# A change to a kernel

A Trainium2 kernel in raw Bass. Each change is traced through the code before it is run; then its result is given, and at the end why.

## The inputs

From the reference program:

~~~python
kernel_name = 'mk_recurrent_d2_jaxref_r8_cbd5b3'
~~~

The reference program's inputs, by name, type and shape:

~~~text
L0_attn_hidden_states: float32 [2, 1024, 128]
L0_attn_Wq: float32 [128, 128]
L0_attn_bq: float32 [128]
L0_attn_Wk: float32 [128, 128]
L0_attn_bk: float32 [128]
L0_attn_Wv: float32 [128, 128]
L0_attn_bv: float32 [128]
L0_attn_Wo: float32 [128, 128]
L0_attn_bo: float32 [128]
L0_attn_rel_emb: float32 [257, 8]
L0_attn_M: float32 [16, 8, 8]
L0_attn_z: float32 [16, 8]
L0_attn_gate_alpha: float32 []
L0_ffn_gate_w: float32 [32, 128]
L0_ffn_gate_bias: float32 [32]
L0_ffn_w_gate: float32 [32, 64, 128]
L0_ffn_w_up: float32 [32, 64, 128]
L0_ffn_w_down: float32 [32, 128, 64]
L0_ffn_sh_gate: float32 [128, 128]
L0_ffn_sh_up: float32 [128, 128]
L0_ffn_sh_down: float32 [128, 128]
L1_attn_Wqkv: float32 [128, 384]
L1_attn_Wproj: float32 [128, 128]
L1_attn_lambda_q1: float32 [64]
L1_attn_lambda_k1: float32 [64]
L1_attn_lambda_q2: float32 [64]
L1_attn_lambda_k2: float32 [64]
L1_ffn_Wqkv: float32 [6, 128, 3072]
L1_ffn_q_scale: float32 [6, 64]
L1_ffn_k_scale: float32 [6, 64]
L1_ffn_Wo: float32 [6, 1024, 128]
L1_ffn_ln_g: float32 [6, 128]
L1_ffn_ln_b: float32 [6, 128]
L1_ffn_W1: float32 [6, 128, 682]
L1_ffn_b1: float32 [6, 682]
L1_ffn_W2: float32 [6, 341, 128]
L1_ffn_b2: float32 [6, 128]
~~~

## The kernel

This version passes the check below. Parts that the changes do not touch are left out, as marked.

~~~python
from contextlib import ExitStack
import concourse.bass as bass
from concourse import mybir
F32 = mybir.dt.float32
BF16 = mybir.dt.bfloat16
ALU = mybir.AluOpType
ACT = mybir.ActivationFunctionType
AX = mybir.AxisListType
P = 128
B, S, D = 2, 1024, 128
T = B * S
NT = T // P
CH = 512
# ... lines 14 to 17 left out
HD = 8
# ... lines 19 to 52 left out
    def ps(self, name, shape, dt=F32):
# ... lines 54 to 65 left out
        ps = st.ps("turned", [P, 8, CH])
# ... lines 67 to 127 left out
def stage_project0(nc, d, xnT, qT, vaug, relmax):
    with Stage(nc, "proj0") as st:
# ... lines 130 to 135 left out
        ones = st.sb("ones", [P, S], BF16)
        ps = st.ps("qkv", [P, 8, CH])
# ... lines 138 to 142 left out
        def _(sp):
# ... lines 144 to 149 left out
            for v in range(3):
                sp.dma_start(d["kp"][v, 0:B * H0, KROWS, :], ones[0:B * H0, :]).then_inc(stored, 16)
                sp.dma_start(d["kp"][v, B * H0:, :, :].rearrange("h r s -> (h r) s"),
                             ones[0:2 * (KROWS + 1), :]).then_inc(stored, 16)
# ... lines 154 to 189 left out
        def _(dve):
            link = Chain(dve, chain)
            dve.memset(ones[:], 1.0).then_inc(ones_ready, 1)
# ... lines 193 to 216 left out
def stage_max0(nc, d, ident, qT, relmax):
    NH = B * H0
    with Stage(nc, "max0") as st:
# ... lines 220 to 226 left out
        ps = st.ps("scores", [P, 4, 2 * CH])
        loaded = [st.sem("loaded0"), st.sem("loaded1")]
        zeroed, scored, maxed = st.sem("zeroed"), st.sem("scored"), st.sem("maxed")
        sel_loaded, bound_ready, rows, rows_out = (st.sem("sel_loaded"), st.sem("bound_ready"), st.sem("rows"),
# ... lines 231 to 254 left out
        def _(pe):
# ... lines 256 to 268 left out
            for u in range(ST):
                out = ps[0:NH, 0, u * P:(u + 1) * P]
                pe.matmul(out, mcol[:, u, :], ident[:], start=True, stop=False)
                for b in range(B):
                    cols = slice(b * S + u * P, b * S + (u + 1) * P)
                    pe.matmul(out, relsel[:, 0, b, :], qpos[:, cols], start=False, stop=False)
                    mm = pe.matmul(out, relsel[:, 1, b, :], qneg[:, cols], start=False, stop=(b == B - 1))
                if u % 4 == 3:
                    mm.then_inc(rows, 1)
        @block.scalar
        def _(act):
            for c in range(2):
                act.wait_ge(rows, c + 1)
# ... lines 282 to 303 left out
def stage_attend0(nc, d, vaug):
# ... lines 305 to 310 left out
    with Stage(nc, "att0") as st:
# ... lines 312 to 318 left out
        pr = st.sb("pr", [P, 4, S])
        vh = st.sb("vh", [P, 2, ST, VW])
        ob = st.sb("ob", [P, 2, CH])
        ps = st.ps("ps", [P, 8, CH])
# ... lines 323 to 367 left out
        def _(pool):
# ... lines 369 to 371 left out
            pool.memset(pr[:], 0.0)
# ... lines 373 to 380 left out
        def _(pe):
# ... lines 382 to 391 left out
            def pv(slot, m, n):
                pe.wait_ge(exp_done, n + 3)
                for J in (2 * m, 2 * m + 1):
                    for c in range(2):
                        quad = 32 * (2 * (J % 2) + c)
                        mm = pe.matmul(ps[quad:quad + VW, 6 + slot, :], vh[:, slot, J, :],
                                       pr[:, J % 4, c * CH:(c + 1) * CH], start=(m == 0), stop=(m == ST // 2 - 1),
                                       skip_group_check=True, tile_position=(0, quad))
# ... lines 400 to 435 left out
        def _(act):
# ... lines 437 to 439 left out
            with act.Fori(0, NG) as g:
# ... lines 441 to 445 left out
                with act.Fori(0, G) as h:
                    for J in range(ST):
# ... lines 448 to 450 left out
                        act.activation(pr[:, J % 4, :],
# ... lines 452 to 495 left out
def stage_combine0(nc, d, qT, sT):
    with Stage(nc, "comb0") as st:
# ... lines 498 to 503 left out
        ps = st.ps("ps", [P, 8, CH])
        weights, sums, chain = st.sem("weights"), st.sem("sums"), st.sem("chain")
# ... lines 506 to 510 left out
        def _(sp):
            for dst, src in ((wo, d["woT"]), (bo, d["bo"]), (mrep, d["mrep"]), (z, d["z"]), (blk, d["headblk"])):
                sp.dma_start(dst[:], src).then_inc(weights, 16)
            sp.dma_start(gate[:, 0:1], d["alpha"].partition_broadcast(P)).then_inc(weights, 16)
            for quad in range(2):
                for b in range(B):
                    rows = d["o0"][1 + b * H0:1 + (b + 1) * H0, quad, :, :]
                    sp.dma_start(num[:, quad, b * S:(b + 1) * S], rows[:, 0:HD, :]).then_inc(sums, 16)
                    sp.dma_start(den[:, quad, b * S:(b + 1) * S],
                                 rows[:, HD:HD + 1, :].broadcast_to((H0, HD, S))).then_inc(sums, 16)
        @block.scalar
        def _(act):
            act.wait_ge(weights, 16 * 6)
# ... lines 524 to 541 left out
        def _(dve):
# ... lines 543 to 545 left out
            dve.wait_ge(weights, 16 * 6)
# ... lines 547 to 579 left out
        ps = st.ps("ps", [P, CH])
# ... lines 581 to 643 left out
def stage_experts(nc, d, xnT, sT, xT):
    NP = E_ // 2
    with Stage(nc, "moe") as st:
# ... lines 647 to 650 left out
        ps = st.ps("ps", [P, 4, CH])
# ... lines 652 to 681 left out
        def _(pe):
# ... lines 683 to 688 left out
            def down(slot, c, k, first=False):
                pe.wait_ge(h_scaled, k + 1)
                pe.matmul(acc[:, c, :], w[:, slot, 2, :], h[:, c % 2, :], start=first, stop=False,
                          skip_group_check=True).then_inc(down_done, 1)
# ... lines 693 to 735 left out
        def _(dve):
# ... lines 737 to 749 left out
            for c in range(NC):
                cols = slice(c * CH, (c + 1) * CH)
# ... lines 752 to 773 left out
def stage_masks(nc, d, ident, identb, negmask):
    with Stage(nc, "masks") as st:
        m = st.sb("m", [P, 2, P])
        ones = st.sb("ones", [P, S], BF16)
# ... lines 778 to 780 left out
        def _(sp):
            sp.dma_start(m[:], d["negmask"]).then_inc(loaded, 16)
            sp.wait_ge(ready, 1)
            sp.dma_start(d["ones1"], ones[0:1, :]).then_inc(stored, 16)
            for h in range(2):
                sp.dma_start(d["k1"][:, :, B * NK1 + h, :].rearrange("v e s -> (v e) s"), ones[0:3 * HD, :]
                             ).then_inc(stored, 16)
            for h in range(2 * QPK):
                sp.dma_start(d["q1"][:, :, B * NQ1 + h, :].rearrange("v e s -> (v e) s"), ones[0:3 * HD, :]
# ... lines 790 to 792 left out
        def _(dve):
            dve.memset(ones[:], 1.0).then_inc(ready, 1)
# ... lines 795 to 797 left out
def stage_project1(nc, d, xnT, vaug):
    with Stage(nc, "proj1") as st:
# ... lines 800 to 803 left out
        ps = st.ps("ps", [P, 6, CH])
# ... lines 805 to 860 left out
        def _(act):
# ... lines 862 to 865 left out
            for j, rows in enumerate((P, P, NV)):
                for c in range(NC):
                    act.wait_ge(mm_done, k + 1)
                    act.copy(r0[0:rows, j, c * CH:(c + 1) * CH], ps[0:rows, k % 6, :]).then_inc(mm_used, 1)
# ... lines 870 to 878 left out
        def _(dve):
            link = Chain(dve, chain)
            dve.memset(vaug[:], 1.0).then_inc(ones_ready, 1)
            for j, rows in enumerate((P, P, NV)):
                dve.wait_ge(mm_used, NC * (j + 1))
                split_parts(link, dve, r0[0:rows, j, :], parts[0:rows, j, 0, :], parts[0:rows, j, 1, :],
                            parts[0:rows, j, 2, :], r1[0:rows, :], r2[0:rows, :])
                dve.sem_inc(split_done, 1)
NLOADS = 3 + 4
def load_packed(eng, dst, src, parts, signal):
    blk = n = 0
    while blk < NPACK:
# ... lines 891 to 893 left out
        rows = dst[blk * HD:end * HD]
        eng.dma_start(rows, src[parts[blk]:parts[blk] + end - blk]).then_inc(signal, 16)
# ... lines 896 to 901 left out
PRU = 8
OROW = QPK
# ... lines 904 to 933 left out
def max_steps():
    full = [("full", p, u) for u in range(4, ST) for p in range(PAIRS)]
    diag = [("diag", None, i) for i in range(4)]
    rest = [("ones", None, 0)] + [("twos", None, u) for u in (2, 6)] + [("threes", p, u) for u in (3, 7)
# ... lines 938 to 949 left out
def stage_attention1(nc, d, vaug, ident, identb, negmask):
    NKH = B * NK1
    NB = KROWS + 1
    with Stage(nc, "attn1") as st:
# ... lines 954 to 960 left out
        pr = st.sb("pr", [P, PRU, 2, CH])
        vh = st.sb("vh", [P, 2, ST, VW])
        ob = st.sb("ob", [P, 2, CH])
        ps = st.ps("ps", [P, 8, CH])
# ... lines 965 to 975 left out
        halves = (slice(0, 64), slice(64, 128))
# ... lines 977 to 1025 left out
        def _(pool):
# ... lines 1027 to 1038 left out
            pool.memset(pr[:], 0.0)
# ... lines 1040 to 1059 left out
        def _(pe):
# ... lines 1061 to 1070 left out
            def max_step(kv, slot, i, first=False):
# ... lines 1072 to 1088 left out
                for half in range(2):
                    bank = ps[:, MAXB + (pos + half) % RING, :]
                    rows = halves[half]
                    if kind != "diag":
                        claim(kv, pos + half, first)
                    queries = lambda p, u: qt[rows, slot, p, place(u), :]
                    keys = lambda lo, hi: kh[rows, slot, lo * P:hi * P]
                    if kind == "diag":
                        for b in range(4):
                            mm = pe.matmul(bank[:, b * P:(b + 1) * P], queries(b // 2, 2 * u + b % 2),
                                           keys(2 * u + b % 2, 2 * u + b % 2 + 1), start=False, stop=True,
                                           skip_group_check=True)
                    elif kind == "full":
                        mm = pe.matmul(bank, queries(p, u), keys(0, 4), start=True, stop=True)
                    elif kind == "ones":
# ... lines 1104 to 1114 left out
            def qk(kv, slot, a):
# ... lines 1116 to 1120 left out
                for J, c, at in hidden_parts(a):
                    for e in range(2):
                        pe.matmul(ps[:, 2 * (a % 2) + e, at:at + P], identb[:], negmask[:, 0, :], start=first, stop=True,
                                  skip_group_check=True)
                    first = False
                for J, c, at in PAIR_UNITS[a % 11]:
                    tiles = later_tiles(J, c)
                    for e in range(2):
                        rows = halves[e]
                        mm = pe.matmul(ps[:, 2 * (a % 2) + e, at:at + tiles * P], kh[rows, slot, J * P:(J + 1) * P],
                                       qt[rows, slot, p, 4 * c + 4 - tiles:4 * c + 4, :].rearrange("p u k -> p (u k)"),
                                       start=first, stop=True, skip_group_check=True)
                mm.then_inc(qk_done, 1)
            def pv(kv, slot, g):
# ... lines 1135 to 1140 left out
                for i in PV_UNITS[g % PIECES]:
                    unit = (UNITS * slot + 11 * (g // PIECES) + i) % PRU
                    for J, c, at in PAIR_UNITS[i]:
                        tiles = later_tiles(J, c)
                        for e in range(2):
                            quad = 32 * (2 * e + c)
                            mm = pe.matmul(ps[quad:quad + VW, OUT, (4 - tiles) * P:CH], vh[:, slot % 2, J, :],
                                           pr[:, unit, e, at:at + tiles * P], start=(J == 0), stop=(J == ST - 2 + c),
                                           skip_group_check=True, tile_position=(0, quad))
# ... lines 1150 to 1178 left out
        def _(act):
# ... lines 1180 to 1191 left out
            with act.Fori(0, NKH // 4) as i:
                for s in range(4):
                    kv = 4 * i + s
                    for a in range(UNITS):
                        J, c, at = PAIR_UNITS[a % 11][-1]
                        width = at + later_tiles(J, c) * P
# ... lines 1198 to 1201 left out
                        act.activation(pr[:, (UNITS * s + a) % PRU, :, 0:width],
                                       ps[:, 2 * (a % 2):2 * (a % 2) + 2, 0:width], ACT.Exp, scale=SCALE
# ... lines 1204 to 1212 left out
        def _(dve):
            def reduce_step(kv, slot, i):
# ... lines 1215 to 1217 left out
                for half in range(2):
                    pos = STEP_POS[i] + half
                    bank = ps[:, MAXB + pos % RING, :]
                    heads = slice(2 * half, 2 * half + 2)
# ... lines 1222 to 1227 left out
                    elif kind == "ones":
# ... lines 1229 to 1261 left out
def stage_combine1(nc, d, sT):
    with Stage(nc, "comb1") as st:
# ... lines 1264 to 1268 left out
        ps = st.ps("ps", [P, 4, CH])
        ps2 = st.ps("ps2", [P, 4, CH])
        weights, chain, mixed, y_done, y_copied = (st.sem("weights"), st.sem("chain"), st.sem("mixed"),
# ... lines 1272 to 1276 left out
        def _(sp):
            sp.dma_start(wp[:], d["wproj"]).then_inc(weights, 16)
            for j in range(4):
                sp.dma_start(lam[:, j, :], d["lam"][j].partition_broadcast(P)).then_inc(weights, 16)
            for j in range(2):
                for b in range(B):
                    rows = d["o1"][OROW + b * NQ1:OROW + (b + 1) * NQ1].rearrange("(n j) r s -> j n r s", j=2)[j]
                    sp.dma_start(num[j][:, b * S:(b + 1) * S], rows[:, 0:HD, :]).then_inc(sums[j], 16)
                    sp.dma_start(den[j][:, b * S:(b + 1) * S],
                                 rows[:, HD:HD + 1, :].broadcast_to((NQ1 // 2, HD, S))).then_inc(sums[j], 16)
# ... lines 1287 to 1294 left out
        def _(pe):
            pe.wait_ge(weights, 16 * 5)
            pe.wait_ge(mixed, 4)
            for b in range(B):
                for t in range(ST):
                    rows = num[1][:, b * S + t * P:b * S + (t + 1) * P]
                    mm = pe.matmul(ps[:, 2 * b + t // 4, (t % 4) * P:(t % 4 + 1) * P], rows, wp[:],
# ... lines 1302 to 1310 left out
        def _(dve):
            link = Chain(dve, chain)
            dve.wait_ge(weights, 16 * 5)
# ... lines 1314 to 1334 left out
                                ).then_inc(y_copied, 1)
DEPTH = 6
DH = 64
WIN = 32
GI = 341
GT = (P, P, GI - 2 * P)
QK_SCALE = 8.0
HH = 8
HC = HH * DH
NPAIR = HH // 2
QT = 96
NQT = 11
NTT = S // P
XW = WIN + S + WIN
OUTS = 6
C_G, C_B, C_B2, C_A, C_GATE, NCOL = 0, 1, 2, 3, 6, 9
PROJ_AT = {1: 3, 2: 4, 3: 5, 5: 6, 6: 7}
PROJ_NEXT_AT = {8: 0, 9: 1, 10: 2}
TURN_AT = {0: 1, 1: 2, 3: 3, 4: 4, 5: 5, 7: 6, 8: 7}
TURN_NEXT_AT = {10: 0}
OUT_AT = {3: 0, 5: 1, 7: 2, 9: 3}
def out_width(e):
    return 2 * QT if e < OUTS - 1 else S - (NQT - 1) * QT
def value_parts(t):
    parts = []
    for q in range(NQT):
        lo, hi = max(q * QT - WIN, t * P), min(q * QT + QT, (t + 1) * P)
        if hi > lo:
            parts.append((q, lo - t * P, lo - (q * QT - WIN), hi - lo))
    return parts
def tiled_count(n, t):
    each = sum(len(value_parts(u)) for u in range(t % 2, NTT, 2))
    return each * n + sum(len(value_parts(u)) for u in range(t % 2, t + 1, 2))
def tile_width(t):
    return min(QT, S - t * QT)
def stage_transformer(nc, d, ident, identb, yT):
    with Stage(nc, "tr") as st:
        xs = st.sb("xs", [P, B, XW])
        w = st.sb("w", [P, 2, 3 * HC + NPAIR * P])
        w1 = st.sb("w1", [P, 2 * GI])
        w2 = st.sb("w2", [P, 3, P])
        cols_all = st.sb("cols_all", [P, DEPTH, NCOL])
        col = st.sb("col", [P, NCOL])
        rope = st.sb("rope", [P, 4, NTT, DH])
        scales = st.sb("scales", [P, DEPTH, 4, DH])
        tab = st.sb("tab", [P, 4, NTT, DH])
        mean = st.sb("mean", [P, P])
        ones = st.sb("ones", [P, DH])
        eps = st.sb("eps", [P, 1])
        ln256 = st.sb("ln256", [P, 1])
        floor = st.sb("floor", [P, 2])
        band32 = st.sb("band32", [P, 2, NPAIR * QT])
        band = st.sb("band", [P, 2, NPAIR * QT], BF16)
        sq = st.sb("sq", [P, 2, HC])
        t12 = st.sb("t12", [P, 2, 2, 2, HC])
        ss = st.sb("ss", [P, 2, 2 * HH])
        rn = st.sb("rn", [P, 2, 2 * HH])
        nq = st.sb("nq", [P, 2, 2, HC])
        qT = st.sb("qT", [P, NPAIR, S])
        kT = st.sb("kT", [P, NPAIR, XW])
        va = st.sb("va", [P, 2, HC])
        v = st.sb("v", [P, NQT, HC])
        pr = st.sb("pr", [P, 2, 2, NPAIR * QT])
        rd = st.sb("rd", [P, NPAIR * QT])
        o = st.sb("o", [P, NPAIR, 4 * QT])
        xf = st.sb("xf", [P, 2, CH])
        xc = st.sb("xc", [P, 2, CH])
        sqf = st.sb("sqf", [P, 2, CH])
        rstd = st.sb("rstd", [P, 2, CH])
        xn = st.sb("xn", [P, 2, CH])
        gl = st.sb("gl", [P, 3, CH])
        hid = st.sb("hid", [P, 3, CH])
        ps = st.ps("ps", [P, 8, CH])
        S_ = st.sem
        loaded_const, const_ready, chain = S_("loaded_const"), S_("const_ready"), S_("chain")
        w_loaded = [S_("w_loaded0"), S_("w_loaded1")]
        ffn_loaded, xs_ready, tab_ready = S_("ffn_loaded"), S_("xs_ready"), S_("tab_ready")
        projected, sq_done, rope_done = S_("projected"), S_("sq_done"), S_("rope_done")
        ss_ready, rn_over, rn_log, rn_ready = S_("ss_ready"), S_("rn_over"), S_("rn_log"), S_("rn_ready")
        summed, nq_ready, turned, qk_ready = S_("summed"), S_("nq_ready"), S_("turned"), S_("qk_ready")
        scores_done, exp_done = S_("scores_done"), S_("exp_done")
        v_done, v_copied = S_("v_done"), S_("v_copied")
        v_tiled = [S_("v_tiled0"), S_("v_tiled1")]
        den_done, num_done, rd_log, rd_ready, o_ready = (S_("den_done"), S_("num_done"), S_("rd_log"),
                                                         S_("rd_ready"), S_("o_ready"))
        out_done, x_added = S_("out_done"), S_("x_added")
        xf_ready, mean_done, centered, squared = S_("xf_ready"), S_("mean_done"), S_("centered"), S_("squared")
        var_done, rstd_log, rstd_done = S_("var_done"), S_("rstd_log"), S_("rstd_done")
        scaled, normed = S_("scaled"), S_("normed")
        up_done, gelu_done, h_ready = S_("up_done"), S_("gelu_done"), S_("h_ready")
# ... lines 1425 to 1430 stand in the diff
        def layers(eng, run):
            run(0, 0, 0, first=True)
            with eng.Fori(0, DEPTH - 1) as L:
                for j in (1, 2, 3):
                    run(4 * L + j, L, j)
                run(4 * L + 4, L + 1, 0)
            for j in (1, 2, 3):
                run(4 * (DEPTH - 1) + j, DEPTH - 1, j, last=(j == 3))
        @block.sync
        def _(sp):
            sp.dma_start(rope[:], d["rope"]).then_inc(loaded_const, 16)
            sp.dma_start(scales[:].rearrange("p l k e -> p (l k e)"),
                         d["qk_scales"].partition_broadcast(P)).then_inc(loaded_const, 16)
            sp.dma_start(cols_all[:], d["col"].rearrange("l p a -> p l a")).then_inc(loaded_const, 16)
            sp.dma_start(band32[:], d["band"]).then_inc(loaded_const, 16)
            def load_half(L, h):
                sp.dma_start(w[:, h, :], d["w_half"][bass.ds(2 * L + h, 1)].rearrange("o p a -> (o p) a")
                             ).then_inc(w_loaded[h], 16)
            def load_ffn(L):
                sp.dma_start(w1[:], d["w1"][bass.ds(L, 1)].rearrange("o p a -> (o p) a")).then_inc(ffn_loaded, 16)
                sp.dma_start(w2[:], d["w2"][bass.ds(L, 1)].rearrange("o p a b -> (o p) a b")
                             ).then_inc(ffn_loaded, 16)
            def tile_values(n, t):
                sp.wait_ge(v_copied, NTT * n + t + 1)
                for q, src, dst, rows in value_parts(t):
                    sp.dma_start(v[dst:dst + rows, q, :], va[src:src + rows, t % 2, :]).then_inc(v_tiled[t % 2], 16)
            def run(n, L, j, first=False, last=False):
                if first:
                    for t in range(3):
                        tile_values(0, t)
                for s in range(NQT):
                    if s == 2 and ((j == 2 and not (isinstance(L, int) and L == DEPTH - 1)) or (j == 0 and not first)):
                        sp.wait_ge(out_done, OUTS * n)
                        load_half(L + 1 if j == 2 else L, 0 if j == 2 else 1)
                    if s == 6 and j == 0 and not first:
                        sp.wait_ge(down_done, 4 * L)
                        load_ffn(L)
                    if s in PROJ_AT:
                        tile_values(n, PROJ_AT[s])
                    if s in PROJ_NEXT_AT and not last:
                        tile_values(n + 1, PROJ_NEXT_AT[s])
            load_half(0, 0)
            load_half(0, 1)
            load_ffn(0)
            sp.wait_ge(const_ready, 2)
            layers(sp, run)
            for t in (NTT - 2, NTT - 1):
                sp.wait_ge(v_tiled[t % 2], 16 * tiled_count(4 * DEPTH - 1, t))
            for h in range(2):
                sp.wait_ge(w_loaded[h], 16 * DEPTH)
            sp.wait_ge(ffn_loaded, 32 * DEPTH)
        @block.tensor
        def _(pe):
            free = [None, None]
            def take(x):
                if free[x] is not None:
                    at_least(pe, *free[x])
            def scores(n, s):
                width = tile_width(s)
                at_least(pe, exp_done, NQT * n + s)
                tile = (QT * s + width - 1) // P
                pe.wait_ge(qk_ready, 2 * (NTT * n + tile) + 2)
                for e in range(2):
                    pe.matmul(ps[:, SC0 + e, 0:NPAIR * QT], identb[:], band[:, 1 if s == 0 else 0, :], start=True,
                              stop=True)
                for p in range(NPAIR):
                    for e in range(2):
                        rows = slice(e * DH, (e + 1) * DH)
                        mm = pe.matmul(ps[:, SC0 + e, p * QT:p * QT + width], kT[rows, p, s * QT:s * QT + P],
                                       qT[rows, p, s * QT:s * QT + width], start=False, stop=True,
                                       skip_group_check=True)
                mm.then_inc(scores_done, 1)
            def project(n, L, j, t):
                h, b = j // 2, j % 2
                g = NTT * n + t
                if t == 0 and b == 0:
                    pe.wait_ge(w_loaded[h], 16 * L + 16)
                if h == 0 and t % 4 == 0:
                    pe.wait_ge(xs_ready, 4 * L + 2 * b + t // 4 + 1)
                for i in range(2):
                    at_least(pe, rope_done, 2 * g - 1 + i)
                    pe.matmul(ps[:, PQ + i, :], xs[:, b, WIN + t * P:WIN + (t + 1) * P],
                              w[:, h, i * HC:(i + 1) * HC], start=True, stop=True).then_inc(projected, 1)
            def values(n, j, t):
                h, b = j // 2, j % 2
                g = NTT * n + t
                take(0)
                pe.matmul(ps[:, X0, :], xs[:, b, WIN + t * P:WIN + (t + 1) * P], w[:, h, 2 * HC:3 * HC], start=True,
                          stop=True).then_inc(v_done, 1)
                free[0] = (v_copied, g + 1)
            def weigh(n, j, s):
                a = NQT * n + s
                width = tile_width(s)
# ... lines 1524 to 1532 stand in the diff
                    pe.wait_ge(v_tiled[u % 2], 16 * tiled_count(n, u))
                for p in range(NPAIR):
                    for e in range(2):
                        head = 2 * p + e
                        mm = pe.matmul(ps[e * DH:(e + 1) * DH, NUM, p * QT:p * QT + width],
                                       v[:, s, head * DH:(head + 1) * DH], pr[:, slot, e, p * QT:p * QT + width],
                                       start=True, stop=True, tile_position=(0, e * DH), skip_group_check=True)
                mm.then_inc(num_done, 1)
            def turn(n, t):
                g = NTT * n + t
                for i, x in ((0, 1), (1, 0)):
                    take(x)
                    pe.wait_ge(nq_ready, 2 * g + 1 + i)
                    for p in range(NPAIR):
                        mm = pe.transpose(ps[:, X0 + x, p * P:(p + 1) * P], nq[:, t % 2, i, p * P:(p + 1) * P], ident[:])
                    mm.then_inc(turned, 1)
                    free[x] = (qk_ready, 2 * g + 1 + i)
            def project_out(n, h, e):
                width = out_width(e)
                slot = 2 * (e % 2) * QT
                take(1)
                pe.wait_ge(o_ready, NQT * n + min(2 * e + 2, NQT))
                for p in range(NPAIR):
                    mm = pe.matmul(ps[:, X1, 0:width], w[:, h, 3 * HC + p * P:3 * HC + (p + 1) * P],
                                   o[:, p, slot:slot + width], start=(p == 0), stop=(p == NPAIR - 1))
                mm.then_inc(out_done, 1)
                free[1] = (x_added, OUTS * n + e + 1)
            def mean_of(k, c):
                take(0)
                pe.wait_ge(xf_ready, k + 1)
                pe.matmul(ps[:, X0, :], mean[:], xf[:, c, :], start=True, stop=True).then_inc(mean_done, 1)
                free[0] = (centered, k + 1)
            def variance(k, c):
                take(0)
                pe.wait_ge(squared, k + 1)
                pe.matmul(ps[:, X0, :], mean[:], sqf[:, c, :], start=True, stop=True).then_inc(var_done, 1)
                free[0] = (rstd_log, k + 1)
            def up(k, c, L, rotated):
                pe.wait_ge(normed, k + 1)
                pe.wait_ge(ffn_loaded, 32 * L + 32)
                for t in range(3):
                    if t == 1:
                        pe.wait_ge(rope_done, 2 * rotated)
                    else:
                        take(0)
                        take(1)
                    rows, lo, bank = GT[t], t * P, (X0, PQ, X0)[t]
                    for half in range(2):
                        mm = pe.matmul(ps[0:rows, bank + half, :], w1[:, half * GI + lo:half * GI + lo + rows],
                                       xn[:, c, :], start=True, stop=True)
                    mm.then_inc(up_done, 1)
                    if t != 1:
                        free[0] = free[1] = (h_ready, 3 * k + t + 1)
            def down(k):
                take(0)
                pe.wait_ge(h_ready, 3 * k + 3)
                for t in range(3):
                    mm = pe.matmul(ps[:, X0, :], w2[0:GT[t], t, :], hid[0:GT[t], t, :], start=(t == 0), stop=(t == 2))
                mm.then_inc(down_done, 1)
                free[0] = (fed, k + 1)
            def feed_step(s, L, f, rotated):
                k = 2 * f
                if s == 0:
                    up(k, 0, L, rotated)
                elif s == 1:
                    down(k)
                elif s == 2:
                    mean_of(k + 1, 1)
                elif s == 3:
                    variance(k + 1, 1)
                elif s == 4:
                    up(k + 1, 1, L, rotated)
                elif s == 5:
                    down(k + 1)
            def run(n, L, j, first=False, last=False):
                h, b = j // 2, j % 2
                feeding = (j == 3 or j == 0) and not first
                if first:
                    for t in range(3):
                        project(0, 0, 0, t)
                        values(0, 0, t)
                    turn(0, 0)
                free[0] = (qk_ready, 2) if first else (v_copied, NTT * n + 3)
                free[1] = (qk_ready, 2 * NTT * n + 1)
                for s in range(NQT):
                    scores(n, s)
                    if s:
                        weigh(n, j, s - 1)
                    elif not first:
                        weigh(n - 1, j - 1, NQT - 1)
                    if s in TURN_AT:
                        turn(n, TURN_AT[s])
                    if s in TURN_NEXT_AT and not last:
                        turn(n + 1, TURN_NEXT_AT[s])
                    if s in PROJ_AT:
                        if feeding and s in (1, 5):
                            f = 2 * L if j == 3 else 2 * L - 1
                            pe.wait_ge(h_ready, 3 * (2 * f + s // 4) + 2)
                        project(n, L, j, PROJ_AT[s])
                        values(n, j, PROJ_AT[s])
                    if s in PROJ_NEXT_AT and not last:
                        project(n + 1, L if j < 3 else L + 1, (j + 1) % 4, PROJ_NEXT_AT[s])
                        values(n + 1, (j + 1) % 4, PROJ_NEXT_AT[s])
                    if s in OUT_AT:
                        project_out(n, h, OUT_AT[s])
                    if s < 2 and not first:
                        project_out(n - 1, ((j - 1) % 4) // 2, OUTS - 2 + s)
                    if feeding:
                        feed_step(s, L if j == 3 else L - 1, 2 * L if j == 3 else 2 * L - 1,
                                  NTT * n + (3 if s == 0 else 6))
                    if h == 1 and s == 8:
                        mean_of(2 * (2 * L + b), 0)
                    if h == 1 and s == 9:
                        variance(2 * (2 * L + b), 0)
            pe.wait_ge(const_ready, 2)
            layers(pe, run)
            n = 4 * DEPTH
            weigh(n - 1, 3, NQT - 1)
            for s in range(6):
                if s < 2:
                    project_out(n - 1, 1, OUTS - 2 + s)
                feed_step(s, DEPTH - 1, 2 * DEPTH - 1, NTT * n)
        @block.scalar
        def _(act):
            def exps(n, j, s):
                act.wait_ge(scores_done, NQT * n + s + 1)
                act.activation(pr[:, (j + s) % 2, :, :], ps[:, SC0:SC0 + 2, 0:NPAIR * QT], ACT.Exp,
                               scale=QK_SCALE).then_inc(exp_done, 1)
            def squares(n, t):
                g = NTT * n + t
                for i in range(2):
                    act.wait_ge(projected, 2 * g + 1 + i)
                    at_least(act, ss_ready, 2 * g - 1 + i)
                    act.activation(sq[:, i, :], ps[:, PQ + i, :], ACT.Square).then_inc(sq_done, 1)
            def copy_v(n, t):
                act.wait_ge(v_done, NTT * n + t + 1)
                if t > 1:
                    act.wait_ge(v_tiled[t % 2], 16 * tiled_count(n, t - 2))
                else:
                    at_least(act, v_tiled[t % 2], 16 * tiled_count(n - 1, NTT - 2 + t))
                act.copy(va[:, t % 2, :], ps[:, X0, :]).then_inc(v_copied, 1)
# ... lines 1674 to 1680 stand in the diff
                g = NTT * n + t
                act.wait_ge(ss_ready, 2 * g + 2)
                act.activation(rn[:, t % 2, :], ss[:, t % 2, :], ACT.Relu, bias=floor[:, 0:1]).then_inc(rn_over, 1)
                act.wait_ge(rn_over, g + 1)
                act.activation(rn[:, t % 2, :], rn[:, t % 2, :], ACT.Ln, bias=floor[:, 1:2],
                               scale=2.0 ** 16).then_inc(rn_log, 1)
                act.wait_ge(rn_log, g + 1)
                act.activation(rn[:, t % 2, :], rn[:, t % 2, :], ACT.Exp, scale=-0.5,
                               bias=ln256[:, 0:1]).then_inc(rn_ready, 1)
            def copy_turned(n, t):
                g = NTT * n + t
                act.wait_ge(turned, 2 * g + 1)
                act.copy(qT[:, :, t * P:(t + 1) * P], ps[:, X1, :].rearrange("p (a c) -> p a c", c=P)
                         ).then_inc(qk_ready, 1)
                act.wait_ge(turned, 2 * g + 2)
                act.copy(kT[:, :, WIN + t * P:WIN + (t + 1) * P], ps[:, X0, :].rearrange("p (a c) -> p a c", c=P)
                         ).then_inc(qk_ready, 1)
            def center_squares(k, c):
                act.wait_ge(centered, k + 1)
                act.activation(sqf[:, c, :], xc[:, c, :], ACT.Square).then_inc(squared, 1)
            def deviations(k, c):
                act.wait_ge(var_done, k + 1)
                act.activation(rstd[:, c, :], ps[:, X0, :], ACT.Ln, bias=eps[:, 0:1]).then_inc(rstd_log, 1)
                act.wait_ge(rstd_log, k + 1)
                act.activation(rstd[:, c, :], rstd[:, c, :], ACT.Exp, scale=-0.5).then_inc(rstd_done, 1)
            def gelus(k):
                for t in range(3):
                    act.wait_ge(up_done, 3 * k + t + 1)
                    rows, bank = GT[t], (X1, PK, X1)[t]
                    act.activation(gl[0:rows, t, :], ps[0:rows, bank, :], ACT.Gelu,
                                   bias=col[0:rows, C_GATE + t:C_GATE + t + 1]).then_inc(gelu_done, 1)
                act.preload_act_table_set("natural_log_exp_and_others")
            def feed_step(s, f):
                k = 2 * f
                if s == 0:
                    gelus(k)
                elif s == 2:
                    center_squares(k + 1, 1)
                elif s == 3:
                    deviations(k + 1, 1)
                elif s == 4:
                    gelus(k + 1)
            def run(n, L, j, first=False, last=False):
                h, b = j // 2, j % 2
                feeding = (j == 3 or j == 0) and not first
                if first:
                    for t in range(3):
                        squares(0, t)
                        copy_v(0, t)
                        if t < 2:
                            roots(0, t)
                    copy_turned(0, 0)
                for s in range(NQT):
                    exps(n, j, s)
                    if s:
                        invert(n, s - 1)
                    elif not first:
                        invert(n - 1, NQT - 1)
                    if s - 1 in PROJ_AT:
                        roots(n, PROJ_AT[s - 1])
                    if s - 1 in PROJ_NEXT_AT and not last:
                        roots(n + 1, PROJ_NEXT_AT[s - 1])
                    if s == 0:
                        roots(n, 2)
                    if s in TURN_AT:
                        copy_turned(n, TURN_AT[s])
                    if s in TURN_NEXT_AT and not last:
                        copy_turned(n + 1, TURN_NEXT_AT[s])
                    if s in PROJ_AT:
                        squares(n, PROJ_AT[s])
                        copy_v(n, PROJ_AT[s])
                    if s in PROJ_NEXT_AT and not last:
                        squares(n + 1, PROJ_NEXT_AT[s])
                        copy_v(n + 1, PROJ_NEXT_AT[s])
                    if feeding:
                        feed_step(s, 2 * L if j == 3 else 2 * L - 1)
                    if h == 1 and s == 8:
                        center_squares(2 * (2 * L + b), 0)
                    if h == 1 and s == 9:
                        deviations(2 * (2 * L + b), 0)
            act.preload_act_table_set("natural_log_exp_and_others")
            act.wait_ge(const_ready, 2)
            layers(act, run)
            invert(4 * DEPTH - 1, NQT - 1)
            for s in range(6):
                feed_step(s, 2 * DEPTH - 1)
        @block.vector
        def _(dve):
            link = Chain(dve, chain)
            def rotate(n, t):
                g = NTT * n + t
                slot = t % 2
                for i in range(2):
                    dve.wait_ge(sq_done, 2 * g + 1 + i)
                    at_least(dve, nq_ready, 2 * g - 2)
                    product = ps[:, PQ + i, :].rearrange("p (h z e) -> p h z e", z=2, e=DH // 2)
                    table = [tab[:, 2 * i + k, t, :].rearrange("p (z e) -> p z e", z=2).unsqueeze(1).broadcast_to(
                        (P, HH, 2, DH // 2)) for k in range(2)]
                    out = [t12[:, slot, i, k, :].rearrange("p (h z e) -> p h z e", z=2, e=DH // 2) for k in range(2)]
                    dve.tensor_tensor(out[0], product, table[0], ALU.mult)
                    dve.tensor_tensor(out[1], product[:, :, ::-1, :], table[1], ALU.mult).then_inc(rope_done, 1)
                    dve.tensor_reduce(ss[:, slot, i * HH:(i + 1) * HH], sq[:, i, :].rearrange("p (h e) -> p h e", e=DH),
                                      AX.X, ALU.add).then_inc(ss_ready, 1)
            def outputs(n, s):
                a = NQT * n + s
# ... lines 1786 to 1794 stand in the diff
                dve.wait_ge(out_done, OUTS * n + e + 1)
                at_least(dve, x_added, OUTS * n + e)
                dve.tensor_tensor(yT[:, lo:lo + width], yT[:, lo:lo + width], ps[:, X1, 0:width],
                                  ALU.add).then_inc(x_added, 1)
            def shifted(dst, b, c, signal):
                lo = c * CH
                src = yT[:, b * S:(b + 1) * S]
                dve.tensor_copy(dst[0:DH, 0:CH], src[0:DH, lo:lo + CH])
                skip = 1 if c == 0 else 0
                dve.tensor_copy(dst[DH:P, skip:CH], src[DH:P, lo - 1 + skip:lo + CH - 1]).then_inc(signal, 1)
            def shift_feed(n, b, c):
                dve.wait_ge(x_added, OUTS * n + (3 if c == 0 else OUTS))
                shifted(xf[:, c, :], b, c, xf_ready)
            def center(k, c):
                dve.wait_ge(mean_done, k + 1)
                dve.wait_ge(xf_ready, k + 1)
                dve.tensor_tensor(xc[:, c, :], xf[:, c, :], ps[:, X0, :], ALU.subtract).then_inc(centered, 1)
            def normalize(k, c):
                dve.wait_ge(rstd_done, k + 1)
                dve.wait_ge(centered, k + 1)
                dve.tensor_tensor(xn[:, c, :], xc[:, c, :], rstd[:, c, :], ALU.mult).then_inc(scaled, 1)
                dve.wait_ge(scaled, k + 1)
                dve.tensor_scalar(xn[:, c, :], xn[:, c, :], col[:, C_G:C_G + 1], col[:, C_B:C_B + 1], ALU.mult,
                                  ALU.add).then_inc(normed, 1)
            def gate(k):
                for t in range(3):
                    rows, bank = GT[t], (X0, PQ, X0)[t]
                    dve.wait_ge(gelu_done, 3 * k + t + 1)
                    dve.scalar_tensor_tensor(hid[0:rows, t, :], ps[0:rows, bank, :], col[0:rows, C_A + t:C_A + t + 1],
                                             gl[0:rows, t, :], ALU.add, ALU.mult).then_inc(h_ready, 1)
            def feed(k, b, c):
                lo = b * S + c * CH
                dve.wait_ge(down_done, k + 1)
                dve.wait_ge(xf_ready, k + 2 - c)
                dve.scalar_tensor_tensor(yT[:, lo:lo + CH], ps[:, X0, :], col[:, C_B2:C_B2 + 1], yT[:, lo:lo + CH],
                                         ALU.add, ALU.add).then_inc(fed, 1)
            def shift_next(k, b, c):
                dve.wait_ge(fed, k + 1)
                shifted(xs[:, b, WIN + c * CH:WIN + (c + 1) * CH], b, c, xs_ready)
            def scale_tables(L):
                for k in range(4):
                    ins = dve.tensor_tensor(tab[:, k, :, :], rope[:, k, :, :],
                                            scales[:, bass.ds(L, 1), k, :].broadcast_to((P, NTT, DH)), ALU.mult)
                ins.then_inc(tab_ready, 1)
                dve.wait_ge(tab_ready, L + 1)
            def feed_step(s, n, f, b):
                k = 2 * f
                if s == 0:
                    gate(k)
                elif s == 1:
                    shift_feed(n - 1, b, 1)
                    feed(k, b, 0)
                elif s == 2:
                    center(k + 1, 1)
                    shift_next(k, b, 0)
                elif s == 3:
                    normalize(k + 1, 1)
                elif s == 4:
                    gate(k + 1)
                elif s == 5:
                    feed(k + 1, b, 1)
                    shift_next(k + 1, b, 1)
            def run(n, L, j, first=False, last=False):
                h, b = j // 2, j % 2
                feeding = (j == 3 or j == 0) and not first
                if first:
                    for t in range(3):
                        rotate(0, t)
                for s in range(NQT):
                    if s:
                        outputs(n, s - 1)
                    elif not first:
                        outputs(n - 1, NQT - 1)
                    if s in PROJ_AT:
                        rotate(n, PROJ_AT[s])
                    if s in PROJ_NEXT_AT and not last:
                        rotate(n + 1, PROJ_NEXT_AT[s])
                    if s in OUT_AT:
                        add_out(n, b, OUT_AT[s])
                    if s < 2 and not first:
# ... lines 1875 to 1893 left out
            dve.memset(ones[:], 1.0)
# ... lines 1895 to 1900 left out
            for b in range(B):
                for c in range(2):
                    shifted(xs[:, b, WIN + c * CH:WIN + (c + 1) * CH], b, c, xs_ready)
# ... lines 1904 to 1915 left out
        def _(pool):
            def combine(g, slot):
# ... lines 1918 to 1923 left out
                for i in range(2):
                    pool.wait_ge(summed, 2 * g + 1 + i)
                    pool.tensor_tensor(nq[:, slot, i, :].rearrange("p (h e) -> p h e", e=DH),
                                       t12[:, slot, i, 0, :].rearrange("p (h e) -> p h e", e=DH),
                                       rn[:, slot, i * HH:(i + 1) * HH].unsqueeze(2).broadcast_to((P, HH, DH)),
# ... lines 1929 to 1991 left out
def stage_final(nc, d, ident, yT):
    with Stage(nc, "final") as st:
# ... lines 1994 to 1997 left out
        ps = st.ps("ps", [P, 4, CH])
# ... lines 1999 to 2002 left out
        def _(act):
            for c in range(NC):
                cols = slice(c * CH, (c + 1) * CH)
# ... lines 2006 to 2010 left out
        def _(dve):
            link = Chain(dve, chain)
            dve.wait_ge(back, 32)
            for c in range(NC):
                cols = slice(c * CH, (c + 1) * CH)
# ... lines 2016 to 2035 left out
def host_arrays(inputs):
# ... lines 2037 to 2053 left out
    a["headblk"] = np.kron(np.eye(H0, dtype=np.float32), np.ones((HD, HD), np.float32))
# ... lines 2055 to 2068 left out
    half = np.arange(0, DH, 2, dtype=np.float32)
    pos = np.arange(S, dtype=np.float32)
    freqs = pos[:, None] * (np.float32(1.0) / np.float32(10000.0) ** (half / np.float32(DH)))[None, :]
    freqs = np.concatenate([freqs, freqs], -1)
    base = (half + np.float32(0.4 * DH)) / np.float32(1.4 * DH)
    scale = base[None, :] ** ((pos - S // 2) / np.float32(WIN // 2))[:, None]
    scale = np.concatenate([scale, scale], -1)
    sign = np.where(np.arange(DH) < DH // 2, np.float32(-1), np.float32(1))
    cos, sin = np.cos(freqs), np.sin(freqs) * sign
    tables = np.stack([cos * scale, sin * scale, cos * (1 / scale), sin * (1 / scale)]).astype(np.float32)
    a["rope"] = c(tables.reshape(4, NTT, P, DH).transpose(2, 0, 1, 3))
    other = (np.arange(DH) + DH // 2) % DH
    qs, ks = g["L1_ffn_q_scale"], g["L1_ffn_k_scale"]
    a["qk_scales"] = c(np.stack([qs, qs[:, other], ks, ks[:, other]], axis=1).reshape(-1))
    behind = np.arange(P)[:, None] - np.arange(QT)[None, :]
    seen = (behind >= 0) & (behind <= WIN)
    seen = np.stack([seen, seen & (np.arange(P)[:, None] >= WIN)], axis=1)
    a["band"] = c(np.tile(np.where(seen, np.float32(0), np.float32(-1e30)), (1, 1, NPAIR)))
    wqkv = g["L1_ffn_Wqkv"].reshape(DEPTH, P, 3, 2, HC).transpose(0, 3, 1, 2, 4).reshape(2 * DEPTH, P, 3 * HC)
    wo = g["L1_ffn_Wo"].reshape(2 * DEPTH, NPAIR, P, P).transpose(0, 2, 1, 3).reshape(2 * DEPTH, P, NPAIR * P)
# ... lines 2089 to 2129 left out
~~~

## The check

Each version is built for the chip and then run in the instruction-level simulator with its race detector on. The run must end, and the outputs must be finite and agree with the reference within bounds. A version can fail by a data race, a semaphore race, a deadlock, NaN or inf, wrong values, a read of memory that it has not written, or a refusal by the build. The simulator fills memory that was never written with NaN and refuses most reads of bytes that still belong to an earlier tile.

## Change 1, to the kernel above

~~~diff
--- before.py
+++ after.py
@@ -1425,6 +1425,8 @@
         down_done, fed, col_ready = S_("down_done"), S_("fed"), S_("col_ready")
         block = st.block()
         SC0, SC1, NUM, DEN, PQ, PK, X0, X1 = range(8)
+        THIRD = NPAIR * WIN
+        dens = ps[:].rearrange("p a b -> p (a b)")[:, DEN * CH - THIRD:DEN * CH + 2 * THIRD]
         def at_least(eng, sem, value):
             if not (isinstance(value, int) and value <= 0):
                 eng.wait_ge(sem, value)
@@ -1524,9 +1526,12 @@
                 slot = (j + s) % 2
                 pe.wait_ge(exp_done, a + 1)
                 at_least(pe, o_ready, a)
-                for e in range(2):
-                    mm = pe.matmul(ps[e * DH:(e + 1) * DH, DEN, 0:NPAIR * QT], ones[:], pr[:, slot, e, :], start=True,
-                                   stop=True, tile_position=(0, e * DH), skip_group_check=True)
+                for third, rows in ((1, slice(0, P)), (0, slice(0, 2 * WIN)), (2, slice(P - 2 * WIN, P))):
+                    for e in range(2):
+                        weights = pr[rows, slot, e, :].rearrange("p (a c) -> p a c", c=QT)
+                        mm = pe.matmul(dens[e * DH:(e + 1) * DH, (2 - third) * THIRD:(3 - third) * THIRD], ones[rows, :],
+                                       weights[:, :, third * WIN:(third + 1) * WIN], start=True, stop=True,
+                                       tile_position=(rows.start, e * DH), skip_group_check=True)
                 mm.then_inc(den_done, 1)
                 t = (QT * s + width - 1) // P
                 for u in range(max(t - 1, 0), t + 1):
@@ -1674,7 +1679,7 @@
             def invert(n, s):
                 a = NQT * n + s
                 act.wait_ge(den_done, a + 1)
-                act.activation(rd[:], ps[:, DEN, 0:NPAIR * QT], ACT.Ln).then_inc(rd_log, 1)
+                act.activation(rd[:], dens, ACT.Ln).then_inc(rd_log, 1)
                 act.wait_ge(rd_log, a + 1)
                 act.activation(rd[:], rd[:], ACT.Exp, scale=-1.0).then_inc(rd_ready, 1)
             def roots(n, t):
@@ -1786,9 +1791,10 @@
                 width = tile_width(s)
                 dve.wait_ge(num_done, a + 1)
                 dve.wait_ge(rd_ready, a + 1)
-                dve.tensor_tensor(o[:, :, (s % 4) * QT:(s % 4) * QT + width],
-                                  ps[:, NUM, 0:NPAIR * QT].rearrange("p (a c) -> p a c", c=QT)[:, :, 0:width],
-                                  rd[:].rearrange("p (a c) -> p a c", c=QT)[:, :, 0:width],
+                thirds = width // WIN
+                dve.tensor_tensor(o[:, :, (s % 4) * QT:(s % 4) * QT + width].rearrange("p a (t c) -> p a t c", c=WIN),
+                                  ps[:, NUM, 0:NPAIR * QT].rearrange("p (a t c) -> p a t c", t=3, c=WIN)[:, :, 0:thirds, :],
+                                  rd[:].rearrange("p (t a c) -> p a t c", t=3, c=WIN)[:, :, ::-1, :][:, :, 0:thirds, :],
                                   ALU.mult).then_inc(o_ready, 1)
             def add_out(n, b, e):
                 lo, width = b * S + 2 * e * QT, out_width(e)
~~~

### Trace

1. Hunks in order.
 - Hunk 1 adds `THIRD = NPAIR * WIN` and `dens`, a flat view of `ps` around the start of bank DEN.
 - Hunk 2, in PE `weigh`, replaces two denominator matmuls by six (three thirds, two head halves). It touches `ones`, `pr`, `dens` and the last matmul's `den_done`.
 - Hunk 3, in ACT `invert`, makes the Ln read `dens` instead of `ps[:, DEN, 0:NPAIR * QT]`.
 - Hunk 4, in DVE `outputs`, gives `o`, `ps[:, NUM]` and `rd` views split by thirds.
 - No semaphore, wait or buffer is added.

2. Where does `dens` lie? `range(8)` gives NUM = 2 and DEN = 3. HH = 8 gives NPAIR = 4, so THIRD = 4 * 32 = 128.
 - The slice is 3 * 512 - 128 = 1408 to 1536 + 256 = 1792, which is 384 columns, the width of `rd`.
 - Columns 1408 to 1535 are bank 2, columns 384 to 511. Columns 1536 to 1791 are bank 3, columns 0 to 255.
 - The first third of `dens` is therefore in bank NUM.
 - The numerators use `p * QT` to `p * QT + width`, at most 3 * 96 + 96 = 384. The bytes are disjoint, and they meet at column 384.

3. The six matmuls, run by hand.
 - third = 1: rows 0 to 127, `dens` 128 to 255, bank 3 columns 0 to 127, positions (0,0) and (0,64).
 - third = 0: rows 0 to 63, `dens` 256 to 383, bank 3 columns 128 to 255, positions (0,0) and (0,64).
 - third = 2: rows 64 to 127, `dens` 0 to 127, bank 2 columns 384 to 511, positions (64,0) and (64,64).
 - Each output stays within one bank. `ones[rows, :]` is [64 or 128, 64] and starts at the same partition as the moving operand, matching the tile row. The outputs start at partition 0 or 64, matching the tile column.
 - The moving operand is [rows, 4, 32], 128 elements, against an output of 128 columns. The printed lines do not show whether the builder accepts differing ranks. The counts agree.

4. Do the shortened row ranges drop keys? `seen` is `behind >= 0` and `behind <= 32`, with behind = key minus query.
 - Queries 0 to 31 see keys 0 to 63, queries 32 to 63 see 32 to 95, and queries 64 to 95 see 64 to 127.
 - Every other weight is exp of about -1e30 * 8, which is 0, so the sums are unchanged.
 - On the last tile, s = 10, the width is 64. The band matmul still fills all 384 score columns, so third 2 sums about 33 ones and its logarithm is finite.

5. Is the order of thirds undone correctly in `outputs`? Column block (2 - third) holds a third, so block 0 is third 2.
 - `"p (t a c) -> p a t c"` followed by `::-1` puts third 0 first, and the slice `0:thirds` then takes 3 at width 96 or 2 at width 64.
 - Within a block the order is pair, then column, matching `weights[:, :, ...]`.
 - The operands are [128, 4, 3, 32], with one tensor input in PSUM and one in SBUF, which VectorE allows. The values come out right.

6. Can row tiles collide in one bank? Thirds 0 and 2 use disjoint row groups and may overlap on the array, but they write banks 3 and 2.
 - Third 1 and the numerators use all rows, so they share row groups with the half-height tiles. Nothing here lets two disjoint row tiles write one bank.
 - Every matmul has `start=True` and none accumulates, so clearing written-bits across bank 2 loses no sum. The Trainium skill states that only bits are cleared, not data.

7. Who else touches bank 2 while `dens` is live? PE, for unit a:
 - `pe.wait_ge(exp_done, a + 1)` and `at_least(pe, o_ready, a)`;
 - six denominator matmuls, the last with `mm.then_inc(den_done, 1)`;
 - `pe.wait_ge(v_tiled[u % 2], ...)`;
 - eight numerator matmuls into `ps[e * DH:(e + 1) * DH, NUM, ...]`, then `num_done`.

 ACT, for the same unit: `act.wait_ge(den_done, a + 1)`, then `act.activation(rd[:], dens, ACT.Ln).then_inc(rd_log, 1)`.
 Before the change this Ln read bank 3 only, while the numerators wrote bank 2. Now its first 128 columns are in bank 2, all partitions.

8. Does anything order the Ln against the numerators? First unit, a = 0: den_done reaches 1, which releases ACT.
 - PE's only remaining waits are on `v_tiled`, raised by SP's DMAs of value tiles. Those depend on `v_copied`, not on `rd_log` or `rd_ready`.
 - In the other direction, ACT waits for `den_done`, not `num_done`. The Ln of unit 0 and the numerators of unit 0 are unordered either way.
 - Middle unit, a = 16 (n = 1, s = 5): den_done = 17 releases the Ln while `v_tiled` is the sole gate on PE. The picture is the same.
 - Last unit, a = 263: `weigh(n - 1, 3, NQT - 1)` against `invert(4 * DEPTH - 1, NQT - 1)`, the same again.
 - PE's queue order fixes denominators before numerators only, and says nothing about ACT.

9. Does disjointness in bytes rescue it? The Trainium skill's PSUM page says that a TensorE write and a ScalarE read on one bank and 32-partition quadrant at the same time raise `PSUM_COLLISION`, even on disjoint columns, with no arbitration, and that guarding must be by bank and quadrant.
 - The numerators write partitions 0 to 63 and 64 to 127 of bank 2, so they cover every quadrant that the Ln reads. This is a bank conflict with no edge between the two sides.

10. Remaining places.
 - DVE's read of NUM waits for `num_done` and `rd_ready`. The latter follows the Ln, so DVE and ACT do not meet in bank 2.
 - The next unit's denominators wait for `o_ready`, which follows both reads. `rd` is rewritten only after `den_done` of the next unit, hence after `o_ready`.
 - Semaphore counts are unchanged: one `den_done` per unit, on the last matmul of an in-order engine. No deadlock arises.

11. Weighing. The arithmetic, ordering of thirds, masks and counts hold. The fault met first is the unordered pair in bank NUM, ACT's Ln of `dens` against PE's numerator matmuls, from the first unit onward. A byte-only detector would let it through, and the mixed-rank matmul operand is a smaller risk of refusal. The forecast is a data race in the form of a PSUM bank conflict.

Verdict before the run: it fails with a data race (chance of passing: 27 in 100).

### Result

The version failed with a data race.

~~~text
PsumBankConflict: PSUM bank conflict (core 0): Activation READ(tr_ps) and the earlier PE WRITE(tr_ps) both use PSUM bank 2, partitions 0-31, and nothing orders them: the earlier instruction is PE instruction #7737 and engine Activation is only synchronized with PE instructions through #7730.
Prior Instruction I-8479 :  PE Matmult out=[dt.float32@tr_ps_set+1312:[[4096, 64], [1, 96]]] in=[dt.float32@tr_pr_set+288:[[1536, 128], [1, 96]], dt.float32@tr_v_set+384:[[5632, 128], [1, 64]]] start_tensor_calc=True stop_tensor_calc=True tile_size=(128, 64) tile_position=(0, 0) 
Current Instruction I-13443 : ACT Activation wait:S[tr_den_done]>=1 out=[dt.float32@tr_rd_set:[[384, 128], [1, 384]]] in=[dt.float32@tr_ps_set+1408:[[4096, 128], [1, 384]], 0, 1, 0] func=ActivationFunctionType.Ln  update:S[tr_rd_log]++1
~~~

## Trying a fix

Step 8 found this: Activation's Ln (`wait:S[tr_den_done]>=1`, columns 1408 to 1791) is synchronized only through PE #7730, while numerator #7737 writes bank 2 at 1312. PE must wait for `rd_log` before the numerators; that keeps thirds 0 and 2 in separate banks.

~~~diff
--- before.py
+++ after.py
@@ -1534,4 +1534,5 @@
                                        tile_position=(rows.start, e * DH), skip_group_check=True)
                 mm.then_inc(den_done, 1)
+                pe.wait_ge(rd_log, a + 1)
                 t = (QT * s + width - 1) // P
                 for u in range(max(t - 1, 0), t + 1):
~~~

`rd_log` reaches a + 1 when the Ln of unit a has read both banks, so every numerator follows it. ACT reaches that Ln after `exps` of the next tile, whose scores PE issues before `weigh`, so no cycle shows. The next `rd_log` increment needs a later `den_done`, so the wait has no semaphore race. The main risk is an ordering dependency in left-out Pool or DVE lines, or another fault hidden behind this first one. Chance of passing: 87 in 100.

The patched version passed the check.

The run confirms that one wait in `weigh` satisfies the check; the version was not run on a chip. The patch cures the fault and keeps the layout by thirds, but gives up the overlap of a unit's Ln with its numerators. "PE must wait for `rd_log`" is too strong: ACT waiting for `num_done` before the Ln would order the pair too. "after `exps` of the next tile" fails for unit 263, which has no next tile.

## Why change 1 failed

The deciding rule is in the Trainium skill's PSUM page: accesses by different engines to one bank and quadrant need ordering, whatever their columns. Before the change the Ln read only bank DEN and the numerators wrote only bank NUM, so these lines needed no edge between them.

A run on a chip could go wrong: the page gives `PSUM_COLLISION`, status 1004 and wrong read data when the accesses overlap in time.

The trace in hindsight. The forecast was right, and steps 7 to 9 decided it. The recount agrees: `dens` spans columns 1408 to 1791; eight numerators follow; a = 16 is n = 1, s = 5; the last unit is 24 * 11 - 1 = 263. Step 3's doubt about the [rows, 4, 32] moving operand is settled: the build accepted it, since the failing version reached the simulator. Step 11's remark about "A byte-only detector" is settled as well, since the checker goes by bank. Step 5's value check is supported by the patched version, which keeps that layout and passed.

To carry over. When a PSUM view is changed so that it reaches another bank, list every other engine's access to that bank in the same 32-partition quadrants and check that waits order them against the view's accesses, even where the columns are disjoint.
